# Reworking the tail of the last token block in a raw-Bass sandwich kernel: low-part work split between GpSimd and VectorE, the final h2 slice, its GELU and its hi/lo split in token halves, and the closing layer norm reordered

A Trainium2 kernel in raw Bass, reviewed for correctness before it was run.

## The reference

~~~python
import numpy as np
import jax
import jax.numpy as jnp
def _softmax(x, axis=-1):
    return jax.nn.softmax(x, axis=axis)
def _gelu(x):
    return jax.nn.gelu(x, approximate=True)
def _silu(x):
    return jax.nn.silu(x)
def _sigmoid(x):
    return jax.nn.sigmoid(x)
def _layernorm(x, axis=-1, eps=1e-05):
    m = jnp.mean(x, axis=axis, keepdims=True)
    v = jnp.var(x, axis=axis, keepdims=True)
    return (x - m) / jnp.sqrt(v + eps)
def _scatter_add(tgt, idx, src, axis=0):
    return tgt.at[idx].add(src)
def _segment_sum(src, seg, n):
    return jax.ops.segment_sum(src, seg, n)
kernel_name = 'mk_sandwich_d1_jaxref_r8_614a85'
def setup_inputs(seed: int=0):
    np.random.seed(seed)
    _w = jnp.asarray
    def _L0_attn_setup():
        import jax, jax.numpy as jnp
        import numpy as np
        DIM = 128
        key = jax.random.key(seed)
        kx, kw = jax.random.split(key)
        x = jax.random.normal(kx, (4, 256, DIM), dtype=jnp.float32)
        W_qkv = jax.random.normal(kw, (3 * DIM, DIM), dtype=jnp.float32) * DIM ** (-0.5)
        return {'x': x, 'W_qkv': W_qkv}
    _L0_attn_in = _L0_attn_setup()
    def _L0_ffn_setup():
        import jax, jax.numpy as jnp
        import numpy as np
        D_IN, D_HID = (128, 512)
        def _ternary(key, shape):
            return jax.random.randint(key, shape, -1, 2).astype(jnp.float32)
        def _tlin(x, w, s):
            return jnp.einsum('bsi,oi->bso', x, w) * s
        key = jax.random.key(seed)
        ks = jax.random.split(key, 12)
        inv = lambda fan: 1.0 / np.sqrt(fan).astype(np.float32)
        return {'x': jax.random.normal(ks[0], (4, 256, D_IN), dtype=jnp.float32), 'w1_w': _ternary(ks[1], (D_HID, D_IN)), 'w1_s': jax.random.uniform(ks[2], (D_HID,), dtype=jnp.float32) * inv(D_IN), 'w2_w': _ternary(ks[3], (D_HID, D_IN)), 'w2_s': jax.random.uniform(ks[4], (D_HID,), dtype=jnp.float32) * inv(D_IN), 'h1_w': _ternary(ks[5], (D_HID, D_HID)), 'h1_s': jax.random.uniform(ks[6], (D_HID,), dtype=jnp.float32) * inv(D_HID), 'h2_w': _ternary(ks[7], (D_HID, D_HID)), 'h2_s': jax.random.uniform(ks[8], (D_HID,), dtype=jnp.float32) * inv(D_HID), 'w3_w': _ternary(ks[9], (D_IN, D_HID)), 'w3_s': jax.random.uniform(ks[10], (D_IN,), dtype=jnp.float32) * inv(D_HID)}
    _L0_ffn_in = _L0_ffn_setup()
    _d = {'L0_attn_x': _L0_attn_in['x'], 'L0_attn_W_qkv': _L0_attn_in['W_qkv'], 'L0_ffn_w1_w': _L0_ffn_in['w1_w'], 'L0_ffn_w1_s': _L0_ffn_in['w1_s'], 'L0_ffn_w2_w': _L0_ffn_in['w2_w'], 'L0_ffn_w2_s': _L0_ffn_in['w2_s'], 'L0_ffn_h1_w': _L0_ffn_in['h1_w'], 'L0_ffn_h1_s': _L0_ffn_in['h1_s'], 'L0_ffn_h2_w': _L0_ffn_in['h2_w'], 'L0_ffn_h2_s': _L0_ffn_in['h2_s'], 'L0_ffn_w3_w': _L0_ffn_in['w3_w'], 'L0_ffn_w3_s': _L0_ffn_in['w3_s']}
    _x0 = _d['L0_attn_x']
    _d['L0_attn_x'] = jax.random.normal(jax.random.fold_in(jax.random.key(seed), 1), (8, 256, 128), dtype=_x0.dtype)
    del _x0
    return _d
def reference(L0_attn_x, L0_attn_W_qkv, L0_ffn_w1_w, L0_ffn_w1_s, L0_ffn_w2_w, L0_ffn_w2_s, L0_ffn_h1_w, L0_ffn_h1_s, L0_ffn_h2_w, L0_ffn_h2_s, L0_ffn_w3_w, L0_ffn_w3_s):
    def _L0_attn_ref(x, W_qkv):
        import jax, jax.numpy as jnp
        import numpy as np
        DIM = 128
        qkv = jnp.einsum('bnd,ed->bne', x, W_qkv)
        B, N, _ = qkv.shape
        qkv = qkv.reshape(B, N, 3, DIM).transpose(2, 0, 1, 3)
        q, k, v = (qkv[0], qkv[1], qkv[2])
        scale = DIM ** (-0.5)
        attn = jnp.einsum('bnd,bmd->bnm', q * scale, k)
        attn = jax.nn.softmax(attn, axis=-1)
        out = jnp.einsum('bnm,bmd->bnd', attn, v)
        return out
    def _L0_ffn_ref(x, w1_w, w1_s, w2_w, w2_s, h1_w, h1_s, h2_w, h2_s, w3_w, w3_s):
        import jax, jax.numpy as jnp
        import numpy as np
        D_IN, D_HID = (128, 512)
        def _ternary(key, shape):
            return jax.random.randint(key, shape, -1, 2).astype(jnp.float32)
        def _tlin(x, w, s):
            return jnp.einsum('bsi,oi->bso', x, w) * s
        h = jax.nn.silu(_tlin(x, w1_w, w1_s)) * _tlin(x, w2_w, w2_s)
        h = jax.nn.gelu(_tlin(h, h1_w, h1_s), approximate=False)
        h = jax.nn.gelu(_tlin(h, h2_w, h2_s), approximate=False)
        return _tlin(h, w3_w, w3_s)
    x = L0_attn_x
    x = x + _layernorm(_L0_attn_ref(_layernorm(x, axis=-1), L0_attn_W_qkv), axis=-1)
    x = x + _layernorm(_L0_ffn_ref(_layernorm(x, axis=-1), L0_ffn_w1_w, L0_ffn_w1_s, L0_ffn_w2_w, L0_ffn_w2_s, L0_ffn_h1_w, L0_ffn_h1_s, L0_ffn_h2_w, L0_ffn_h2_s, L0_ffn_w3_w, L0_ffn_w3_s), axis=-1)
    return x
_drawn_inputs = setup_inputs
def setup_inputs(seed=0):
    import zlib
    import numpy as np
    out = dict(_drawn_inputs(seed))
    spreads = {}
    factors = {}
    for name, (base, spread) in spreads.items():
        noise = np.random.default_rng([zlib.crc32(name.encode()), seed]).standard_normal(out[name].shape)
        drawn = base * np.exp(spread * noise) if base else spread * noise
        out[name] = jnp.asarray(drawn.astype(out[name].dtype))
    for name, factor in factors.items():
        out[name] = (out[name] * factor).astype(out[name].dtype)
    return out
~~~

## The kernel before

This version passed the check below.

Parts that the change does not touch are left out, as marked.

~~~python
from contextlib import ExitStack
import numpy as np
import concourse.bass as bass
from concourse import mybir
P = 128
BATCHES, SEQ, D = 8, 256, 128
HID = 512
TILES = BATCHES * SEQ // P
TB = 4
TOK = TB * P
BLOCKS = TILES // TB
LAST = BLOCKS - 1
KT = HID // P
EPS = 1e-5
SCALE = float(D) ** -0.5
WARM = (8, 10, 6, 4, 6, 4, 10, 4)
S_W1, S_W2, S_H1, S_H2, S_W3 = 0, KT, 2 * KT, 3 * KT, 4 * KT
N_SCALES = 4 * KT + 1
def sandwich_kernel(nc, x, w_attn, w12, h1, h2, w3, scales, out):
    f32, f32r = mybir.dt.float32, mybir.dt.float32r
    ACT, ALU = mybir.ActivationFunctionType, mybir.AluOpType
    AX = mybir.AxisListType.X
# ... lines 23 to 25 left out
    with ctx:
        def sb(name, shape, dt=f32):
            return ctx.enter_context(nc.sbuf_tensor(name, shape, dt))
        def bank(name):
            return ctx.enter_context(nc.psum_tensor(name, [P, 512], f32))
        def sem(name):
            return ctx.enter_context(nc.semaphore(name))
# ... lines 33 to 52 left out
        FLAG_GROUPS = ((W12, H1 + 1), (H2, W3 + 1))
# ... lines 54 to 77 left out
        silu1 = sb("silu1", [P, 2, TOK])
        act_full = sb("act_full", [P, 4, TOK])
        a1_hi, a1_lo = sb("a1_hi", [P, KT, TOK], f32r), sb("a1_lo", [P, KT, TOK], f32r)
        a2_hi, a2_lo = sb("a2_hi", [P, KT, TOK], f32r), sb("a2_lo", [P, KT, TOK], f32r)
        a3_hi, a3_lo = sb("a3_hi", [P, KT, TOK], f32r), sb("a3_lo", [P, KT, TOK], f32r)
        yT = sb("yT", [P, TOK])
        F = [bank(f"F{i}") for i in range(4)]
        A = [bank(f"A{i}") for i in range(4)]
        x_loaded = [sem(f"x_loaded{b}") for b in range(BLOCKS)]
        wa_loaded, w12_loaded, sc_loaded = sem("wa_loaded"), sem("w12_loaded"), sem("sc_loaded")
        h1_loaded, h2_loaded, w3_loaded = sem("h1_loaded"), sem("h2_loaded"), sem("w3_loaded")
        warm_ready = sem("warm_ready")
        zeroed, ident_ready = sem("zeroed"), sem("ident_ready")
        qk_summed, qk_copied, qk_split, qk_ready = sem("qk_summed"), sem("qk_copied"), sem("qk_split"), sem("qk_ready")
        wv_split, wv_ready = sem("wv_split"), sem("wv_ready")
        w12_split, w12_ready = sem("w12_split"), sem("w12_ready")
        h1_split, h1_ready = sem("h1_split"), sem("h1_ready")
        h2_split, h2_ready = sem("h2_split"), sem("h2_ready")
        w3_split, w3_ready = sem("w3_split"), sem("w3_ready")
        lo_sums_ready, flags_in_psum, flags_ready = sem("lo_sums_ready"), sem("flags_in_psum"), sem("flags_ready")
        chain = sem("vector_chain")
        x1_shifted = sem("x1_shifted")
        var_ready = [sem(f"var_ready{i}") for i in range(4)]
        rstd_ready = [sem(f"rstd_ready{i}") for i in range(4)]
        xn_ready, xT_in_psum, xT_hi_ready, xT_ready = sem("xn_ready"), sem("xT_in_psum"), sem("xT_hi_ready"), sem("xT_ready")
        gT_in_psum, gT_hi_ready, gT_ready = sem("gT_in_psum"), sem("gT_hi_ready"), sem("gT_ready")
        v_in_psum, v_hi_ready, v_ready = sem("v_in_psum"), sem("v_hi_ready"), sem("v_ready")
        scores_ready, max_ready, probs_ready, sums_ready = sem("scores_ready"), sem("max_ready"), sem("probs_ready"), sem("sums_ready")
        pT_in_psum, pT_hi_ready, pT_ready = sem("pT_in_psum"), sem("pT_hi_ready"), sem("pT_ready")
        oT_in_psum, oT_ready = sem("oT_in_psum"), sem("oT_ready")
        o_in_psum, x1_ready, xn2_ready = sem("o_in_psum"), sem("x1_ready"), sem("xn2_ready")
        x2T_in_psum, x2T_hi_ready, x2T_ready = sem("x2T_in_psum"), sem("x2T_hi_ready"), sem("x2T_ready")
        up_in_psum, silu_ready, a1_full, a1_hi_ready, a1_lo_dve = sem("up_in_psum"), sem("silu_ready"), sem("a1_full"), sem("a1_hi_ready"), sem("a1_lo_dve")
        a1_lo_pool = sem("a1_lo_pool")
        h1_in_psum, a2_full, a2_hi_ready, a2_lo_pool, a2_lo_dve = (
            sem("h1_in_psum"), sem("a2_full"), sem("a2_hi_ready"), sem("a2_lo_pool"), sem("a2_lo_dve"))
        h2_in_psum, a3_full, a3_hi_ready, a3_lo_pool, a3_lo_dve = (
            sem("h2_in_psum"), sem("a3_full"), sem("a3_hi_ready"), sem("a3_lo_pool"), sem("a3_lo_dve"))
        yT_in_psum, yT_ready, y_in_psum = sem("yT_in_psum"), sem("yT_ready"), sem("y_in_psum")
        y_shift_ready, yn_ready, out_ready, out_stored = sem("y_shift_ready"), sem("yn_ready"), sem("out_ready"), sem("out_stored")
        def a1_lo_done(b, o):
            return (a1_lo_pool, POOL_A1 * b + o + 1) if o < POOL_A1 else (a1_lo_dve, (KT - POOL_A1) * b + o - POOL_A1 + 1)
        def a2_lo_done(b, o):
            return (a2_lo_pool, POOL_A2 * b + o + 1) if o < POOL_A2 else (a2_lo_dve, (KT - POOL_A2) * b + o - POOL_A2 + 1)
        def a3_lo_done(b, o):
            return (a3_lo_pool, POOL_A3 * b + o + 1) if o < POOL_A3 else (a3_lo_dve, (KT - POOL_A3) * b + o - POOL_A3 + 1)
        block = ctx.enter_context(nc.Block())
        @block.sync
        def _(sp):
            def load_x(b):
                sp.dma_start(xs[:, TB * b:TB * (b + 1), :].rearrange("p (g j) d -> p g (j d)", j=2),
                             x_view[:, 2 * b:2 * b + 2, :]).then_inc(x_loaded[b], 16)
            load_x(0)
            sp.dma_start(wa_raw[:, :], w_attn).then_inc(wa_loaded, 16)
            load_x(1)
            sp.dma_start(w12_raw[:, :], w12).then_inc(w12_loaded, 16)
            sp.dma_start(sc[:, :], scales).then_inc(sc_loaded, 16)
            sp.dma_start(h1_raw[:, :, :], h1.rearrange("(k p) o -> p k o", p=P)).then_inc(h1_loaded, 16)
            load_x(2)
            sp.dma_start(h2_raw[:, :, :], h2.rearrange("(k p) o -> p k o", p=P)).then_inc(h2_loaded, 16)
            load_x(3)
            sp.dma_start(w3_raw[:, :], w3).then_inc(w3_loaded, 16)
            for b in range(LAST):
                sp.wait_ge(out_ready, b + 1)
                sp.dma_start(out_view[:, 2 * b:2 * b + 2, :],
                             outs[:, TB * b:TB * (b + 1), :].rearrange("p (g j) d -> p g (j d)", j=2)).then_inc(out_stored, 16)
            for g in range(2):
                sp.wait_ge(out_ready, BLOCKS + g)
                sp.dma_start(out_view[:, 2 * LAST + g, :],
                             outs[:, TB * LAST + 2 * g:TB * LAST + 2 * g + 2, :].rearrange("p j d -> p (j d)")).then_inc(out_stored, 16)
            sp.wait_ge(out_stored, 16 * (BLOCKS + 1))
        @block.gpsimd
        def _(pool):
# ... lines 151 to 157 left out
            def rsqrt(ln, b):
                pool.wait_ge(var_ready[ln], b + 1)
                nc.gpsimd.tensor_tensor(rstd[:, ln, :], ve[:, ln, :], minus_half[:, :], ALU.pow).then_inc(rstd_ready[ln], 1)
            def lo_part(b, o, dst, hi, hi_sem, full_sem, done):
                pool.wait_ge(hi_sem, KT * b + o + 1)
                pool.wait_ge(full_sem, KT * b + o + 1)
                nc.gpsimd.tensor_tensor(dst[:, o, :], act_full[:, o, :], hi[:, o, :].bitcast(f32), ALU.subtract).then_inc(done, 1)
            def last_add(b):
                pool.wait_ge(yn_ready, TB * (b + 1))
# ... lines 167 to 169 left out
            def weights_lo(lo, raw, hi, split, n, done):
                pool.wait_ge(split, n)
                nc.gpsimd.tensor_tensor(lo, raw, hi.bitcast(f32), ALU.subtract).then_inc(done, 1)
            def h2_weights_lo(slices):
                for k in slices:
                    weights_lo(h2_lo[:, k, :], h2_raw[:, k, :], h2_hi[:, k, :], h2_split, k + 1, h2_ready)
            rsqrt(LN_X, 0)
            weights_lo(w12_lo[:, :], w12_raw[:, :], w12_hi[:, :], w12_split, 1, w12_ready)
# ... lines 178 to 181 left out
                weights_lo(h1_lo[:, k, :], h1_raw[:, k, :], h1_hi[:, k, :], h1_split, k + 1, h1_ready)
            rsqrt(LN_O, 0)
            h2_weights_lo((0, 1))
            rsqrt(LN_X1, 0)
            h2_weights_lo((2, 3))
            weights_lo(w3_lo[:, :], w3_raw[:, :], w3_hi[:, :], w3_split, 1, w3_ready)
            for o in range(POOL_A1):
                lo_part(0, o, a1_lo, a1_hi, a1_hi_ready, a1_full, a1_lo_pool)
            rsqrt(LN_X, 2)
            for b in range(BLOCKS):
                if b > 0:
                    rsqrt(LN_Y, b - 1)
                for o in range(POOL_A2):
                    lo_part(b, o, a2_lo, a2_hi, a2_hi_ready, a2_full, a2_lo_pool)
                if b + 1 < BLOCKS:
                    rsqrt(LN_O, b + 1)
                if b + 3 < BLOCKS:
                    rsqrt(LN_X, b + 3)
                if b + 1 < BLOCKS:
                    rsqrt(LN_X1, b + 1)
                if b > 0:
                    last_add(b - 1)
                for o in range(POOL_A3):
                    lo_part(b, o, a3_lo, a3_hi, a3_hi_ready, a3_full, a3_lo_pool)
                if b + 1 < BLOCKS:
                    for o in range(POOL_A1):
                        lo_part(b + 1, o, a1_lo, a1_hi, a1_hi_ready, a1_full, a1_lo_pool)
            for g in range(2):
                pool.wait_ge(var_ready[LN_Y], BLOCKS + g)
                nc.gpsimd.tensor_tensor(rstd[:, LN_Y, 2 * g:2 * g + 2], ve[:, LN_Y, 2 * g:2 * g + 2],
                                        minus_half[:, 0:2], ALU.pow).then_inc(rstd_ready[LN_Y], 1)
        @block.scalar
        def _(act):
            def hi_from_psum(dst, src, ready, n, done):
                act.wait_ge(ready, n)
                nc.scalar.activation(dst, src, ACT.Copy).then_inc(done, 1)
            def exps(b):
                for t in range(TB):
                    g, j = divmod(t, 2)
                    if j == 0:
                        act.wait_ge(max_ready, 2 * b + g + 1)
                    if b > 0 and t == 0:
                        act.wait_ge(pT_in_psum, 2 * b)
                        act.wait_ge(x1_ready, b)
                    nc.scalar.activation(probs[:, t, :], S_BANK[g][:, j * SEQ:(j + 1) * SEQ], ACT.Exp,
                                         bias=neg_max[:, t:t + 1], accum_out=sums[:, t:t + 1]).then_inc(probs_ready, 1)
            def front(b, part):
                if part == 0:
                    if b > 0:
                        act.wait_ge(scores_ready, 2 * b)
                    hi_from_psum(xT_hi[:, :], A[1][:, :], xT_in_psum, b + 1, xT_hi_ready)
                else:
                    hi_from_psum(gT_hi[:, :], A[1][:, :], gT_in_psum, b + 1, gT_hi_ready)
                    if b > 0:
                        act.wait_ge(oT_in_psum, b)
                    hi_from_psum(v_hi[:, :, :], A[2][:, :], v_in_psum, b + 1, v_hi_ready)
            def probs_hi(b):
                for g in range(2):
                    if b > 0 and g == 0:
                        act.wait_ge(oT_in_psum, b)
                    hi_from_psum(pT_hi[:, g, :], PT_BANK[g][:, :], pT_in_psum, 2 * b + g + 1, pT_hi_ready)
            def attention_T(b):
                act.wait_ge(oT_in_psum, b + 1)
                if b > 0:
                    act.wait_ge(o_in_psum, b)
                nc.scalar.activation(oT[:, :], A[0][:, :], ACT.Copy).then_inc(oT_ready, 1)
            def x2T(b):
                if b > 0:
                    act.wait_ge(up_in_psum, KT * b)
                hi_from_psum(x2T_hi[:, :], A[3][:, :], x2T_in_psum, b + 1, x2T_hi_ready)
            def silus(b, slices):
                for o in slices:
                    act.wait_ge(up_in_psum, KT * b + o + 1)
                    if KT * b + o >= 2:
                        act.wait_ge(a1_full, KT * b + o - 1)
                    nc.scalar.activation(silu1[:, o % 2, :], F[2 * (o % 2)][:, :], ACT.Silu,
                                         scale=sc[:, S_W1 + o:S_W1 + o + 1]).then_inc(silu_ready, 1)
            def gelu(b, o, first_scale, in_psum, slot_free, done):
                act.wait_ge(in_psum, KT * b + o + 1)
                act.wait_ge(*slot_free)
                nc.scalar.activation(act_full[:, o, :], F[o][:, :], ACT.Gelu,
                                     scale=sc[:, first_scale + o:first_scale + o + 1]).then_inc(done, 1)
            def gelu1(b, o):
                gelu(b, o, S_H1, h1_in_psum, a1_lo_done(b, o), a2_full)
            def gelu2(b, o):
                gelu(b, o, S_H2, h2_in_psum, a2_lo_done(b, o), a3_full)
            def scaled_yT(b):
                act.wait_ge(yT_in_psum, b + 1)
                if b > 0:
                    act.wait_ge(y_in_psum, b)
                nc.scalar.activation(yT[:, :], A[1][:, :], ACT.Copy, scale=sc[:, S_W3:S_W3 + 1]).then_inc(yT_ready, 1)
            def y_normalised(b):
                act.wait_ge(y_shift_ready, b + 1)
                if b > 0:
                    act.wait_ge(out_ready, b)
                for t in range(TB):
                    nc.scalar.activation(y_n[:, t, :], A[2][:, t * D:(t + 1) * D], ACT.Identity,
                                         bias=y_shift[:, t:t + 1], scale=rstd[:, LN_Y, t:t + 1]).then_inc(yn_ready, 1)
            def weights_hi(dst, raw, loaded, split):
                act.wait_ge(loaded, 16)
                nc.scalar.activation(dst, raw, ACT.Copy).then_inc(split, 1)
            def sum_of_lo(n, lo, ready, count):
                act.wait_ge(ready, count)
                if n > 0:
                    act.wait_ge(lo_sums_ready, n)
                nc.scalar.activation(lo_abs[:, 0:LO_COLUMNS[n]], lo, ACT.Abs,
                                     accum_out=lo_sums[:, n:n + 1]).then_inc(lo_sums_ready, 1)
            LO_COLUMNS = (2 * HID, KT * HID, KT * HID, KT * D)
            S_BANK = (A[3], A[0])
            PT_BANK = (A[3], A[1])
            act.wait_ge(qk_summed, 1)
            nc.scalar.activation(qk[:, :], F[0][:, 0:D], ACT.Copy, scale=SCALE).then_inc(qk_copied, 1)
            act.wait_ge(sc_loaded, 16)
            def h1_weights_hi(slices):
                for k in slices:
                    weights_hi(h1_hi[:, k, :], h1_raw[:, k, :], h1_loaded, h1_split)
# ... lines 298 to 314 left out
            silus(0, range(KT))
            sum_of_lo(H2, h2_lo[:, :, :].rearrange("p k o -> p (k o)"), h2_ready, KT)
            sum_of_lo(W3, w3_lo[:, :], w3_ready, 1)
            for b in range(BLOCKS):
# ... lines 319 to 326 left out
                gelu1(b, 3)
                if b + 2 < BLOCKS:
                    front(b + 2, 0)
                if b > 0:
                    y_normalised(b - 1)
                gelu2(b, 0)
                gelu2(b, 1)
                gelu2(b, 2)
                if b + 2 < BLOCKS:
                    front(b + 2, 1)
                if b + 1 < BLOCKS:
                    x2T(b + 1)
                gelu2(b, 3)
                if b + 1 < BLOCKS:
                    silus(b + 1, (0, 1))
                if b < LAST:
                    scaled_yT(b)
                    silus(b + 1, (2, 3))
            for g in range(2):
                c = slice(g * SEQ, (g + 1) * SEQ)
                act.wait_ge(yT_in_psum, BLOCKS + g)
                if g == 0:
                    act.wait_ge(y_in_psum, LAST)
                nc.scalar.activation(yT[:, c], A[(1, 3)[g]][:, c], ACT.Copy, scale=sc[:, S_W3:S_W3 + 1]).then_inc(yT_ready, 1)
        @block.vector
        def _(dve):
            links = [0]
            def link(ins):
                links[0] += 1
                ins.then_inc(chain, 1)
                dve.wait_ge(chain, links[0])
            def lo_part(dst, full, hi, hi_sem, n, done):
                dve.wait_ge(hi_sem, n)
                nc.vector.tensor_tensor(dst, full, hi.bitcast(f32), ALU.subtract).then_inc(done, 1)
            def statistics(ln, tiles):
                for t in range(TB):
                    last = nc.vector.bn_stats(stats[:, ln, t, :], tiles(t))
                link(last)
                for t in range(TB):
                    last = nc.vector.bn_aggr(mv[:, ln, t, :], stats[:, ln, t, :])
                link(last)
            def x_statistics(b):
                dve.wait_ge(x_loaded[b], 16)
                statistics(LN_X, lambda t: xs[:, TB * b + t, :])
                nc.vector.tensor_scalar(ve[:, LN_X, :], mv[:, LN_X, :, 1], EPS, None, ALU.add).then_inc(var_ready[LN_X], 1)
            def x_normalised(b):
                if b > 0:
                    dve.wait_ge(xT_in_psum, b)
                normalise(b, LN_X, lambda t: xs[:, TB * b + t, :], xn, xn_ready)
            def normalise(b, ln, src, dst, done):
                dve.wait_ge(rstd_ready[ln], b + 1)
                for t in range(TB):
                    nc.vector.tensor_scalar(dst[:, t, :], src(t), mv[:, ln, t, 0:1], rstd[:, ln, t:t + 1],
                                            ALU.subtract, ALU.mult).then_inc(done, 1)
            def maxima(b, batches):
                for g in batches:
                    s = (A[3], A[0])[g]
                    dve.wait_ge(scores_ready, 2 * b + g + 1)
                    if b > 0 and g == 0:
                        dve.wait_ge(probs_ready, TB * b)
                    nc.vector.tensor_reduce(neg_max[:, 2 * g:2 * g + 2], s[:, :].rearrange("p (j m) -> p j m", j=2),
                                            AX, ALU.max, negate=True).then_inc(max_ready, 1)
# ... lines 389 to 393 left out
            def probs_lo(b):
                dve.wait_ge(probs_ready, TB * (b + 1))
                nc.vector.scalar_tensor_tensor(eps_s2[:, :], sums[:, :], EPS, sums[:, :], ALU.mult, ALU.mult).then_inc(sums_ready, 1)
                for g, s in enumerate((A[3], A[1])):
                    lo_part(pT_lo[:, g, :], s[:, :], pT_hi[:, g, :], pT_hi_ready, 2 * b + g + 1, pT_ready)
            def attention_out(b):
                dve.wait_ge(o_in_psum, b + 1)
                o = lambda t: A[3][:, t * D:(t + 1) * D]
                statistics(LN_O, o)
                dve.wait_ge(sums_ready, b + 1)
                nc.vector.tensor_tensor(ve[:, LN_O, :], mv[:, LN_O, :, 1], eps_s2[:, :], ALU.add).then_inc(var_ready[LN_O], 1)
            def x1_block(b):
                o = lambda t: A[3][:, t * D:(t + 1) * D]
                dve.wait_ge(rstd_ready[LN_O], b + 1)
                for t in range(TB):
                    last = nc.vector.scalar_tensor_tensor(x1[:, TB * b + t, :], o(t), rstd[:, LN_O, t:t + 1], xs[:, TB * b + t, :],
                                                          ALU.mult, ALU.add)
                last.then_inc(x1_ready, 1)
                nc.vector.tensor_tensor(o_shift[:, TB * b:TB * (b + 1)], mv[:, LN_O, :, 0], rstd[:, LN_O, :], ALU.mult)
                dve.wait_ge(x1_ready, b + 1)
                x1t = lambda t: x1[:, TB * b + t, :]
                statistics(LN_X1, x1t)
                nc.vector.tensor_scalar(ve[:, LN_X1, :], mv[:, LN_X1, :, 1], EPS, None, ALU.add).then_inc(var_ready[LN_X1], 1)
            def x1_normalised(b):
                if b > 0:
                    dve.wait_ge(x2T_in_psum, b)
                normalise(b, LN_X1, lambda t: x1[:, TB * b + t, :], xn2, xn2_ready)
            def x2T_part(b):
                lo_part(x2T_lo[:, :], A[3][:, :], x2T_hi[:, :], x2T_hi_ready, b + 1, x2T_ready)
            def gated(b, o):
                dve.wait_ge(silu_ready, KT * b + o + 1)
                if b > 0:
                    dve.wait_ge(*a3_lo_done(b - 1, o))
                nc.vector.scalar_tensor_tensor(act_full[:, o, :], F[2 * (o % 2) + 1][:, :], sc[:, S_W2 + o:S_W2 + o + 1],
                                               silu1[:, o % 2, :], ALU.mult, ALU.mult).then_inc(a1_full, 1)
                act_hi(b, o, a1_hi, a1_full, a1_hi_ready, h1_in_psum, KT * b)
            def act_hi(b, o, hi, full_sem, hi_sem, used_sem, used):
                if b > 0 and o == 0:
                    dve.wait_ge(used_sem, used)
                dve.wait_ge(full_sem, KT * b + o + 1)
                nc.vector.tensor_copy(hi[:, o, :], act_full[:, o, :]).then_inc(hi_sem, 1)
            def a2_parts(b, o):
                act_hi(b, o, a2_hi, a2_full, a2_hi_ready, h2_in_psum, KT * b)
                if o >= POOL_A2:
                    act_lo(b, o, a2_lo, a2_hi, a2_hi_ready, a2_full, a2_lo_dve)
            def a3_parts(b, o):
                act_hi(b, o, a3_hi, a3_full, a3_hi_ready, yT_in_psum, b)
                if o >= POOL_A3:
                    act_lo(b, o, a3_lo, a3_hi, a3_hi_ready, a3_full, a3_lo_dve)
            def act_lo(b, o, dst, hi, hi_sem, full_sem, done):
                dve.wait_ge(full_sem, KT * b + o + 1)
                lo_part(dst[:, o, :], act_full[:, o, :], hi[:, o, :], hi_sem, KT * b + o + 1, done)
            def gates(b, slices):
                for o in slices:
                    gated(b, o)
                for o in slices:
                    if o >= POOL_A1:
                        act_lo(b, o, a1_lo, a1_hi, a1_hi_ready, a1_full, a1_lo_dve)
            def y_statistics(b):
                dve.wait_ge(y_in_psum, b + 1)
                if b > 0:
                    dve.wait_ge(yn_ready, TB * b)
                statistics(LN_Y, lambda t: A[2][:, t * D:(t + 1) * D])
                nc.vector.tensor_scalar(ve[:, LN_Y, :], mv[:, LN_Y, :, 1], EPS, None, ALU.add).then_inc(var_ready[LN_Y], 1)
            def y_shifts(b):
                dve.wait_ge(rstd_ready[LN_Y], b + 1)
                link(nc.vector.tensor_tensor(y_shift[:, :], mv[:, LN_Y, :, 0], rstd[:, LN_Y, :], ALU.mult))
                nc.vector.scalar_tensor_tensor(y_shift[:, :], y_shift[:, :], -1.0, o_shift[:, TB * b:TB * (b + 1)],
                                               ALU.mult, ALU.subtract).then_inc(y_shift_ready, 1)
            def shift_x1(b):
                for t in range(TB):
                    nc.vector.tensor_scalar(x1[:, TB * b + t, :], x1[:, TB * b + t, :], o_shift[:, TB * b + t:TB * b + t + 1],
                                            None, ALU.subtract).then_inc(x1_shifted, 1)
            def last_out(g):
                y = lambda t: A[(2, 0)[g]][:, t * D:(t + 1) * D]
                tiles = (2 * g, 2 * g + 1)
                dve.wait_ge(y_in_psum, BLOCKS + g)
                for t in tiles:
                    last = nc.vector.bn_stats(stats[:, LN_Y, t, :], y(t))
                link(last)
                for t in tiles:
                    last = nc.vector.bn_aggr(mv[:, LN_Y, t, :], stats[:, LN_Y, t, :])
                link(last)
                c = slice(2 * g, 2 * g + 2)
                nc.vector.tensor_scalar(ve[:, LN_Y, c], mv[:, LN_Y, c, 1], EPS, None, ALU.add).then_inc(var_ready[LN_Y], 1)
                for t in tiles:
                    last = nc.vector.tensor_scalar(outs[:, TB * LAST + t, :], y(t), mv[:, LN_Y, t, 0:1], None, ALU.subtract)
                link(last)
                dve.wait_ge(rstd_ready[LN_Y], BLOCKS + g)
                dve.wait_ge(x1_shifted, TB)
                for t in tiles:
                    last = nc.vector.scalar_tensor_tensor(outs[:, TB * LAST + t, :], outs[:, TB * LAST + t, :], rstd[:, LN_Y, t:t + 1],
                                                          x1[:, TB * LAST + t, :], ALU.mult, ALU.add)
                last.then_inc(out_ready, 1)
            def copy_flags(group, source):
                dve.wait_ge(flags_in_psum, group + 1)
                c = slice(*FLAG_GROUPS[group])
                nc.vector.tensor_copy(flags[0:1, c], source[0:1, c]).then_inc(flags_ready, 1)
            x_statistics(0)
            dve.wait_ge(wa_loaded, 16)
            nc.vector.tensor_copy(wv_hi[:, :], wa_raw[:, 2 * D:3 * D]).then_inc(wv_split, 1)
            lo_part(wv_lo[:, :], wa_raw[:, 2 * D:3 * D], wv_hi[:, :], wv_split, 1, wv_ready)
            x_normalised(0)
            dve.wait_ge(qk_copied, 1)
            nc.vector.tensor_copy(qk_hi[:, :], qk[:, :]).then_inc(qk_split, 1)
            lo_part(qk_lo[:, :], qk[:, :], qk_hi[:, :], qk_split, 1, qk_ready)
            xT_part(0)
            x_statistics(1)
# ... lines 502 to 516 left out
            for b in range(BLOCKS):
# ... lines 518 to 521 left out
                if b > 0:
                    y_shifts(b - 1)
                if b == LAST:
                    shift_x1(b)
                if b == 0:
# ... lines 527 to 538 left out
                    xT_part(b + 2)
                if b + 1 < BLOCKS:
                    x1_block(b + 1)
                a3_parts(b, 0)
                if b + 1 < BLOCKS:
                    x1_normalised(b + 1)
                a3_parts(b, 1)
                a3_parts(b, 2)
                if b + 2 < BLOCKS:
                    gv_part(b + 2)
                if b + 1 < BLOCKS:
                    x2T_part(b + 1)
                a3_parts(b, 3)
                if b + 1 < BLOCKS:
                    gates(b + 1, (0, 1))
                if b + 2 < BLOCKS:
                    maxima(b + 2, (0,))
                if b + 1 < BLOCKS:
                    gates(b + 1, (2, 3))
                if b + 2 < BLOCKS:
                    maxima(b + 2, (1,))
            for g in range(2):
                last_out(g)
        @block.tensor
        def _(pe):
            def product(out, terms):
                last = None
                for n, (w_hi, w_lo, x_hi, x_lo) in enumerate(terms):
                    for m, (w, v) in enumerate(((w_hi, x_hi), (w_hi, x_lo), (w_lo, x_hi))):
                        last = nc.tensor.matmul(out, w, v, start=(n == 0 and m == 0), stop=(n == len(terms) - 1 and m == 2))
                return last
            def ffn_product(n, groups, hi_ready=None, lo_ready=None):
                last_slice = len(groups[0][1]) - 1
                for k in range(last_slice + 1):
# ... lines 573 to 654 left out
            def x2_transposes(b):
# ... lines 656 to 658 left out
                last.then_inc(x2T_in_psum, 1)
            def up(b, slices):
                pe.wait_ge(x2T_ready, b + 1)
                for o in slices:
                    if o >= 2:
                        pe.wait_ge(a1_full, KT * b + o - 1)
                    elif b > 0:
                        pe.wait_ge(a3_full, KT * (b - 1) + 2 * o + 2)
                    columns = [slice(m * HID + o * P, m * HID + (o + 1) * P) for m in range(2)]
                    ffn_product(W12, [(F[2 * (o % 2) + m][:, :], [(w12_hi[:, c], w12_lo[:, c], x2T_hi[:, :], x2T_lo[:, :])])
                                      for m, c in enumerate(columns)])[-1].then_inc(up_in_psum, 1)
            def hidden(b, slices, flag_n, w_hi, w_lo, x_hi, x_lo, bank_free, hi_sem, lo_done, done):
                groups = []
                for o in slices:
                    pe.wait_ge(*bank_free(o))
                    c = slice(o * P, (o + 1) * P)
                    groups.append((F[o][:, :], [(w_hi[:, k, c], w_lo[:, k, c], x_hi[:, k, :], x_lo[:, k, :]) for k in range(KT)]))
                first = slices[0] == 0
                for last in ffn_product(flag_n, groups, (lambda k: (hi_sem, KT * b + k + 1)) if first else None,
                                        (lambda k: lo_done(b, k)) if first else None):
                    last.then_inc(done, 1)
            def down(b):
                pe.wait_ge(gT_ready, min(b + 3, BLOCKS))
                ffn_product(W3, [(A[1][:, :], [(w3_hi[:, k * D:(k + 1) * D], w3_lo[:, k * D:(k + 1) * D], a3_hi[:, k, :], a3_lo[:, k, :])
                                               for k in range(KT)])],
                            lambda k: (a3_hi_ready, KT * b + k + 1), lambda k: a3_lo_done(b, k))[0].then_inc(yT_in_psum, 1)
            def last_down(g):
                c = slice(g * SEQ, (g + 1) * SEQ)
                ffn_product(W3, [(A[(1, 3)[g]][:, c], [(w3_hi[:, k * D:(k + 1) * D], w3_lo[:, k * D:(k + 1) * D],
                                                        a3_hi[:, k, c], a3_lo[:, k, c]) for k in range(KT)])],
                            (lambda k: (a3_hi_ready, KT * LAST + k + 1)) if g == 0 else None,
                            (lambda k: a3_lo_done(LAST, k)) if g == 0 else None)[0].then_inc(yT_in_psum, 1)
            def last_y_transposes(g):
                pe.wait_ge(yT_ready, BLOCKS + g)
                for t in (2 * g, 2 * g + 1):
                    last = nc.tensor.transpose(A[(2, 0)[g]][:, t * P:(t + 1) * P], yT[:, t * P:(t + 1) * P], ident[:, :])
                last.then_inc(y_in_psum, 1)
            def y_transposes(b):
                pe.wait_ge(yT_ready, b + 1)
                pe.wait_ge(v_ready, min(b + 3, BLOCKS))
                for t in range(TB):
                    last = nc.tensor.transpose(A[2][:, t * P:(t + 1) * P], yT[:, t * P:(t + 1) * P], ident[:, :])
                last.then_inc(y_in_psum, 1)
            def h1_layer(b, slices):
                hidden(b, slices, H1, h1_hi, h1_lo, a1_hi, a1_lo, lambda o: (a1_full, KT * b + 3 + o // 2),
                       a1_hi_ready, a1_lo_done, h1_in_psum)
            def h2_layer(b, slices):
                hidden(b, slices, H2, h2_hi, h2_lo, a2_hi, a2_lo, lambda o: (a2_full, KT * b + o + 1),
                       a2_hi_ready, a2_lo_done, h2_in_psum)
            def keep_warm(n):
                for _ in range(n):
# ... lines 710 to 738 left out
            for b in range(BLOCKS):
# ... lines 740 to 752 left out
                    attention_transposes(b + 1)
                if b == 0:
                    read_flag(H2)
                    read_flag(W3)
                if b + 2 < BLOCKS:
                    front_transposes(b + 2)
                h2_layer(b, (0, 1))
                h2_layer(b, (2,))
                if b + 2 < BLOCKS:
                    front_projections(b + 2)
                if b + 1 < BLOCKS:
                    x2_transposes(b + 1)
                h2_layer(b, (3,))
                if b + 1 < BLOCKS:
                    up(b + 1, (0, 1))
                if b < LAST:
                    down(b)
                if b + 2 < BLOCKS:
                    front_scores(b + 2, (0,))
                if b + 1 < BLOCKS:
                    up(b + 1, (2, 3))
                if b + 2 < BLOCKS:
                    front_scores(b + 2, (1,))
            last_down(0)
            last_down(1)
            last_y_transposes(0)
            last_y_transposes(1)
def kernel(**inputs):
    import concourse.bacc as bacc
    from concourse.bass_utils import run_bass_kernel_spmd
    a = {name: np.asarray(value) for name, value in inputs.items()}
    w_qkv = a["L0_attn_W_qkv"]
    arrays = {
        "x": a["L0_attn_x"],
        "w_attn": np.concatenate([w_qkv[:D], w_qkv[D:2 * D], w_qkv[2 * D:].T], axis=1),
        "w12": np.concatenate([a["L0_ffn_w1_w"].T, a["L0_ffn_w2_w"].T], axis=1),
# ... lines 789 to 795 left out
    args = [nc.dram_tensor(name, v.shape, mybir.dt.from_np(v.dtype), kind="ExternalInput").ap() for name, v in arrays.items()]
    out = nc.dram_tensor("out", (BATCHES, SEQ, D), mybir.dt.float32, kind="ExternalOutput").ap()
    sandwich_kernel(nc, *args, out)
    result = run_bass_kernel_spmd(nc, [arrays], core_ids=[0])
    return result.results[0]["out"]
~~~

## The change

The change shortens the serial tail after the last block. In that block GpSimd hands one low-part slice of `a2` and one of `a3` to VectorE. The last output slice of the h2 layer, its GELU and its hi/lo split are done in two halves of 256 tokens, so ScalarE and VectorE can start on the first half while TensorE computes the second. The closing layer norm is split into `last_statistics` and `last_out`, so VectorE gathers the second half's statistics while GpSimd computes the first half's reciprocal root.

~~~diff
--- before.py
+++ after.py
@@ -95,9 +95,9 @@
         h2_split, h2_ready = sem("h2_split"), sem("h2_ready")
         w3_split, w3_ready = sem("w3_split"), sem("w3_ready")
         lo_sums_ready, flags_in_psum, flags_ready = sem("lo_sums_ready"), sem("flags_in_psum"), sem("flags_ready")
         chain = sem("vector_chain")
-        x1_shifted = sem("x1_shifted")
+        x1_shifted, y_centred = sem("x1_shifted"), sem("y_centred")
         var_ready = [sem(f"var_ready{i}") for i in range(4)]
         rstd_ready = [sem(f"rstd_ready{i}") for i in range(4)]
         xn_ready, xT_in_psum, xT_hi_ready, xT_ready = sem("xn_ready"), sem("xT_in_psum"), sem("xT_hi_ready"), sem("xT_ready")
         gT_in_psum, gT_hi_ready, gT_ready = sem("gT_in_psum"), sem("gT_hi_ready"), sem("gT_ready")
@@ -114,14 +114,16 @@
         h2_in_psum, a3_full, a3_hi_ready, a3_lo_pool, a3_lo_dve = (
             sem("h2_in_psum"), sem("a3_full"), sem("a3_hi_ready"), sem("a3_lo_pool"), sem("a3_lo_dve"))
         yT_in_psum, yT_ready, y_in_psum = sem("yT_in_psum"), sem("yT_ready"), sem("y_in_psum")
         y_shift_ready, yn_ready, out_ready, out_stored = sem("y_shift_ready"), sem("yn_ready"), sem("out_ready"), sem("out_stored")
+        def on_pool(b, slices):
+            return slices - (b == LAST)
         def a1_lo_done(b, o):
             return (a1_lo_pool, POOL_A1 * b + o + 1) if o < POOL_A1 else (a1_lo_dve, (KT - POOL_A1) * b + o - POOL_A1 + 1)
         def a2_lo_done(b, o):
-            return (a2_lo_pool, POOL_A2 * b + o + 1) if o < POOL_A2 else (a2_lo_dve, (KT - POOL_A2) * b + o - POOL_A2 + 1)
+            return (a2_lo_pool, POOL_A2 * b + o + 1) if o < on_pool(b, POOL_A2) else (a2_lo_dve, (KT - POOL_A2) * b + o - on_pool(b, POOL_A2) + 1)
         def a3_lo_done(b, o):
-            return (a3_lo_pool, POOL_A3 * b + o + 1) if o < POOL_A3 else (a3_lo_dve, (KT - POOL_A3) * b + o - POOL_A3 + 1)
+            return (a3_lo_pool, POOL_A3 * b + o + 1) if o < on_pool(b, POOL_A3) else (a3_lo_dve, (KT - POOL_A3) * b + o - on_pool(b, POOL_A3) + 1)
         block = ctx.enter_context(nc.Block())
         @block.sync
         def _(sp):
             def load_x(b):
@@ -190,9 +192,9 @@
             rsqrt(LN_X, 2)
             for b in range(BLOCKS):
                 if b > 0:
                     rsqrt(LN_Y, b - 1)
-                for o in range(POOL_A2):
+                for o in range(on_pool(b, POOL_A2)):
                     lo_part(b, o, a2_lo, a2_hi, a2_hi_ready, a2_full, a2_lo_pool)
                 if b + 1 < BLOCKS:
                     rsqrt(LN_O, b + 1)
                 if b + 3 < BLOCKS:
@@ -200,9 +202,9 @@
                 if b + 1 < BLOCKS:
                     rsqrt(LN_X1, b + 1)
                 if b > 0:
                     last_add(b - 1)
-                for o in range(POOL_A3):
+                for o in range(on_pool(b, POOL_A3)):
                     lo_part(b, o, a3_lo, a3_hi, a3_hi_ready, a3_full, a3_lo_pool)
                 if b + 1 < BLOCKS:
                     for o in range(POOL_A1):
                         lo_part(b + 1, o, a1_lo, a1_hi, a1_hi_ready, a1_full, a1_lo_pool)
@@ -335,14 +337,22 @@
                 if b + 2 < BLOCKS:
                     front(b + 2, 1)
                 if b + 1 < BLOCKS:
                     x2T(b + 1)
-                gelu2(b, 3)
+                if b < LAST:
+                    gelu2(b, 3)
                 if b + 1 < BLOCKS:
                     silus(b + 1, (0, 1))
                 if b < LAST:
                     scaled_yT(b)
                     silus(b + 1, (2, 3))
+            for g in range(2):
+                c = slice(g * SEQ, (g + 1) * SEQ)
+                act.wait_ge(h2_in_psum, KT * BLOCKS + g)
+                if g == 0:
+                    act.wait_ge(*a2_lo_done(LAST, KT - 1))
+                nc.scalar.activation(act_full[:, KT - 1, c], F[KT - 1][:, c], ACT.Gelu,
+                                     scale=sc[:, S_H2 + KT - 1:S_H2 + KT]).then_inc(a3_full, 1)
             for g in range(2):
                 c = slice(g * SEQ, (g + 1) * SEQ)
                 act.wait_ge(yT_in_psum, BLOCKS + g)
                 if g == 0:
@@ -433,14 +443,19 @@
                 dve.wait_ge(full_sem, KT * b + o + 1)
                 nc.vector.tensor_copy(hi[:, o, :], act_full[:, o, :]).then_inc(hi_sem, 1)
             def a2_parts(b, o):
                 act_hi(b, o, a2_hi, a2_full, a2_hi_ready, h2_in_psum, KT * b)
-                if o >= POOL_A2:
+                if o >= on_pool(b, POOL_A2):
                     act_lo(b, o, a2_lo, a2_hi, a2_hi_ready, a2_full, a2_lo_dve)
             def a3_parts(b, o):
                 act_hi(b, o, a3_hi, a3_full, a3_hi_ready, yT_in_psum, b)
-                if o >= POOL_A3:
+                if o >= on_pool(b, POOL_A3):
                     act_lo(b, o, a3_lo, a3_hi, a3_hi_ready, a3_full, a3_lo_dve)
+            def last_a3_parts(g):
+                o, c, n = KT - 1, slice(g * SEQ, (g + 1) * SEQ), KT * BLOCKS + g
+                dve.wait_ge(a3_full, n)
+                nc.vector.tensor_copy(a3_hi[:, o, c], act_full[:, o, c]).then_inc(a3_hi_ready, 1)
+                lo_part(a3_lo[:, o, c], act_full[:, o, c], a3_hi[:, o, c], a3_hi_ready, n, a3_lo_dve)
             def act_lo(b, o, dst, hi, hi_sem, full_sem, done):
                 dve.wait_ge(full_sem, KT * b + o + 1)
                 lo_part(dst[:, o, :], act_full[:, o, :], hi[:, o, :], hi_sem, KT * b + o + 1, done)
             def gates(b, slices):
@@ -463,9 +478,9 @@
             def shift_x1(b):
                 for t in range(TB):
                     nc.vector.tensor_scalar(x1[:, TB * b + t, :], x1[:, TB * b + t, :], o_shift[:, TB * b + t:TB * b + t + 1],
                                             None, ALU.subtract).then_inc(x1_shifted, 1)
-            def last_out(g):
+            def last_statistics(g):
                 y = lambda t: A[(2, 0)[g]][:, t * D:(t + 1) * D]
                 tiles = (2 * g, 2 * g + 1)
                 dve.wait_ge(y_in_psum, BLOCKS + g)
                 for t in tiles:
@@ -477,12 +492,14 @@
                 c = slice(2 * g, 2 * g + 2)
                 nc.vector.tensor_scalar(ve[:, LN_Y, c], mv[:, LN_Y, c, 1], EPS, None, ALU.add).then_inc(var_ready[LN_Y], 1)
                 for t in tiles:
                     last = nc.vector.tensor_scalar(outs[:, TB * LAST + t, :], y(t), mv[:, LN_Y, t, 0:1], None, ALU.subtract)
-                link(last)
+                last.then_inc(y_centred, 1)
+            def last_out(g):
                 dve.wait_ge(rstd_ready[LN_Y], BLOCKS + g)
+                dve.wait_ge(y_centred, g + 1)
                 dve.wait_ge(x1_shifted, TB)
-                for t in tiles:
+                for t in (2 * g, 2 * g + 1):
                     last = nc.vector.scalar_tensor_tensor(outs[:, TB * LAST + t, :], outs[:, TB * LAST + t, :], rstd[:, LN_Y, t:t + 1],
                                                           x1[:, TB * LAST + t, :], ALU.mult, ALU.add)
                 last.then_inc(out_ready, 1)
             def copy_flags(group, source):
@@ -547,17 +564,23 @@
                 if b + 2 < BLOCKS:
                     gv_part(b + 2)
                 if b + 1 < BLOCKS:
                     x2T_part(b + 1)
-                a3_parts(b, 3)
+                if b < LAST:
+                    a3_parts(b, 3)
+                else:
+                    last_a3_parts(0)
+                    last_a3_parts(1)
                 if b + 1 < BLOCKS:
                     gates(b + 1, (0, 1))
                 if b + 2 < BLOCKS:
                     maxima(b + 2, (0,))
                 if b + 1 < BLOCKS:
                     gates(b + 1, (2, 3))
                 if b + 2 < BLOCKS:
                     maxima(b + 2, (1,))
+            for g in range(2):
+                last_statistics(g)
             for g in range(2):
                 last_out(g)
         @block.tensor
         def _(pe):
@@ -681,14 +704,20 @@
                 pe.wait_ge(gT_ready, min(b + 3, BLOCKS))
                 ffn_product(W3, [(A[1][:, :], [(w3_hi[:, k * D:(k + 1) * D], w3_lo[:, k * D:(k + 1) * D], a3_hi[:, k, :], a3_lo[:, k, :])
                                                for k in range(KT)])],
                             lambda k: (a3_hi_ready, KT * b + k + 1), lambda k: a3_lo_done(b, k))[0].then_inc(yT_in_psum, 1)
+            def last_h2_slice(g):
+                c, o = slice(g * SEQ, (g + 1) * SEQ), slice((KT - 1) * P, KT * P)
+                pe.wait_ge(a2_full, KT * BLOCKS)
+                ffn_product(H2, [(F[KT - 1][:, c], [(h2_hi[:, k, o], h2_lo[:, k, o], a2_hi[:, k, c], a2_lo[:, k, c])
+                                                    for k in range(KT)])])[0].then_inc(h2_in_psum, 1)
             def last_down(g):
                 c = slice(g * SEQ, (g + 1) * SEQ)
                 ffn_product(W3, [(A[(1, 3)[g]][:, c], [(w3_hi[:, k * D:(k + 1) * D], w3_lo[:, k * D:(k + 1) * D],
                                                         a3_hi[:, k, c], a3_lo[:, k, c]) for k in range(KT)])],
-                            (lambda k: (a3_hi_ready, KT * LAST + k + 1)) if g == 0 else None,
-                            (lambda k: a3_lo_done(LAST, k)) if g == 0 else None)[0].then_inc(yT_in_psum, 1)
+                            lambda k: (a3_hi_ready, KT * LAST + k + 1 + (g if k == KT - 1 else 0)),
+                            lambda k: (a3_lo_dve, a3_lo_done(LAST, k)[1] + g) if k == KT - 1 else a3_lo_done(LAST, k),
+                            )[0].then_inc(yT_in_psum, 1)
             def last_y_transposes(g):
                 pe.wait_ge(yT_ready, BLOCKS + g)
                 for t in (2 * g, 2 * g + 1):
                     last = nc.tensor.transpose(A[(2, 0)[g]][:, t * P:(t + 1) * P], yT[:, t * P:(t + 1) * P], ident[:, :])
@@ -761,9 +790,10 @@
                 if b + 2 < BLOCKS:
                     front_projections(b + 2)
                 if b + 1 < BLOCKS:
                     x2_transposes(b + 1)
-                h2_layer(b, (3,))
+                if b < LAST:
+                    h2_layer(b, (3,))
                 if b + 1 < BLOCKS:
                     up(b + 1, (0, 1))
                 if b < LAST:
                     down(b)
@@ -772,8 +802,10 @@
                 if b + 1 < BLOCKS:
                     up(b + 1, (2, 3))
                 if b + 2 < BLOCKS:
                     front_scores(b + 2, (1,))
+            last_h2_slice(0)
+            last_h2_slice(1)
             last_down(0)
             last_down(1)
             last_y_transposes(0)
             last_y_transposes(1)
~~~

## The check

The check is the build for the chip, then a run in the instruction-level simulator with its race detector on. The run must end, and the outputs must be finite and agree with the reference within bounds. The ways it can end:

A. it passes
B. a data race: two accesses to the same memory (SBUF, PSUM or DRAM) that nothing orders, a PSUM bank conflict among them
C. a semaphore race: a wait that different increments can meet, or an increment or clear that is not ordered with a wait and can change what the wait sees
D. deadlock or hang: instructions wait on each other for ever, whether the build finds the cycle, the simulator stops, or the run times out
E. NaN or inf turns up in an output or on the way
F. wrong values: finite, but they differ from the reference by more than the check allows
G. a read of memory that was never written or still holds another tile's data, or an access out of bounds
H. the build refuses the kernel: no space, an operand or instruction that the hardware rules do not allow, or a check of the builder such as low-precision accumulation
I. the chip stops the program with an error

## The review, before the run

**PSUM bank F[3] (least trusted).** `last_h2_slice(g)` writes `F[KT - 1][:, c]`, with `c` as columns 0–255 for g=0 and 256–511 for g=1. An fp32 bank holds 512 columns, so both halves lie in one bank and on all four quadrants.

`h2_in_psum` stands at 12 after three blocks and at 15 after slices 0, 1 and 2 of the last block. `last_h2_slice(0)` makes it 16 and `last_h2_slice(1)` makes it 17.

ScalarE waits `act.wait_ge(h2_in_psum, KT * BLOCKS + g)`, which is 16 for g=0. It then reads `F[KT - 1][:, 0:256]`.

TensorE's only visible wait before g=1 is `pe.wait_ge(a2_full, KT * BLOCKS)`, already met for g=0. No `hi_ready` or `lo_ready` is passed. TensorE therefore streams at least four k-slices of matmuls into columns 256–511 while ScalarE reads columns 0–255.

ScalarE's other wait, `a2_lo_done(LAST, KT - 1)`, was met before h2 began its last slice. Nothing orders the read with the second half's writes.

The Trainium skill's PSUM page says a TensorE write and a ScalarE read in the same bank and quadrant collide even at disjoint columns. Ordering must be by bank, not by address. The neighbouring code obeys this: `last_down` uses `A[(1, 3)[g]]` and `last_y_transposes` uses `A[(2, 0)[g]]`, one bank per half. The old slice 3 was read only after the whole bank was finished.

**Accumulation bits in F[3].** The g=1 group's start clears bits for the whole bank, but the g=0 group has finished and its data stays. Safe.

**a2 counts.** Let P be `POOL_A2`. In the last block GpSimd does P−1 slices and VectorE the rest. The VectorE target for slice 3 is 3(4−P)+3−(P−1)+1 = 3(4−P)+(5−P), which equals its increments. `a2_parts` and the pool loop use the same `on_pool`. This needs P≥1, which the existing pool loops suggest, although the constants are not shown.

**a3 counts.** `a3_full` and `a3_hi_ready` reach 15, then 16 and 17, matching `n = KT * BLOCKS + g`. With P now `POOL_A3`, `a3_lo_dve` before the halves is 3(4−P)+(4−P). Each half adds one, and `last_down` asks for `a3_lo_done(LAST, k)[1] + g`. Slice 3 is always VectorE's in the last block.

**act_full slice 3.** ScalarE overwrites it after `a2_lo_done(LAST, 3)`. VectorE's hi copy precedes that low part, so both readers are done. The g=1 GELU writes columns disjoint from those VectorE reads for g=0.

**Deadlock.** VectorE's extra low parts wait on the same `a2_full` or `a3_full` value that `act_hi` already waits on. `last_statistics(1)` needs `y_in_psum` 5, which comes from `last_down(1)` and ScalarE. Neither waits for `last_out(0)`. No cycle.

**Closing norm.** `var_ready[LN_Y]` and `rstd_ready[LN_Y]` reach 4 and 5, as awaited. `y_centred` has one increment per half, from VectorE in order, and is awaited at g+1. `ve`, `rstd`, `stats` and `outs` are disjoint by half. The statistics read A[2] while the second transposes write A[0], which is a different bank.

**Shapes and numerics.** The 256-column matmuls fit one bank, and the slice and scale indices are right. Sums keep the same terms, so no drift is expected.

Chances: A 11%, B 80%, C 1%, D 3%, E 1%, F 2%, G 1%, H 1%, I 0%.

Forecast: B

## The result

The version failed with a data race.

~~~text
PsumBankConflict: PSUM bank conflict (core 0): Activation READ(F3) and the earlier PE WRITE(F3) both use PSUM bank 3, partitions 0-31, and nothing orders them: the earlier instruction is PE instruction #657 and engine Activation is only synchronized with PE instructions through #649. Two engines may not access one 2048-byte PSUM bank within the same 32-partition quadrant at the same time, reads included and whether or not their bytes overlap (here partitions 0-127 on PE and 0-127 on Activation): the bank is one single-ported RAM per partition and the hardware does not arbitrate. On trn2 the NEFF runs to completion and NRT reports TRAINIUM_NC_ERROR_TYPE_PSUM_COLLISION (NRT_EXEC_COMPLETED_WITH_ERR, code 1004), a colliding read can return corrupted data and a colliding Activation or DVE write is mostly dropped; measured for every pairing of a PE write, an Activation read or write and a DVE read or write in one block, clean across quadrants and across banks. Order the two with a semaphore wait, or put them on different banks. (neuron-cc's scheduler fences such pairs, in a pass concourse does not run; Tile serializes the accesses to each PSUM bank.)
Prior Instruction I-2389 :  PE Matmult out=[dt.float32@F3_set+256:[[512, 128], [1, 256]]] in=[dt.float32r@a2_lo_set+1792:[[2048, 128], [1, 256]], dt.float32r@h2_hi_set+1920:[[2048, 128], [1, 128]]] start_tensor_calc=False stop_tensor_calc=True tile_size=(128, 128) tile_position=(0, 0)  update:S[h2_in_psum]++1
Current Instruction I-551 : ACT Activation wait:S[a2_lo_dve]>=5 out=[dt.float32@act_full_set+1536:[[2048, 128], [1, 256]]] in=[dt.float32@F3_set:[[512, 128], [1, 256]], 0, dt.float32@sc_set+15:[[17, 128], [1, 1]], 0] func=ActivationFunctionType.Gelu  update:S[a3_full]++1
~~~

## The repair

A later version passed the same check. Against the failing version:

~~~diff
--- before.py
+++ after.py
@@ -344,26 +344,26 @@
                     silus(b + 1, (0, 1))
                 if b < LAST:
                     scaled_yT(b)
                     silus(b + 1, (2, 3))
             for g in range(2):
                 c = slice(g * SEQ, (g + 1) * SEQ)
                 act.wait_ge(h2_in_psum, KT * BLOCKS + g)
                 if g == 0:
                     act.wait_ge(*a2_lo_done(LAST, KT - 1))
-                nc.scalar.activation(act_full[:, KT - 1, c], F[KT - 1][:, c], ACT.Gelu,
+                nc.scalar.activation(act_full[:, KT - 1, c], (F[3], A[3])[g][:, c], ACT.Gelu,
                                      scale=sc[:, S_H2 + KT - 1:S_H2 + KT]).then_inc(a3_full, 1)
             for g in range(2):
                 c = slice(g * SEQ, (g + 1) * SEQ)
                 act.wait_ge(yT_in_psum, BLOCKS + g)
                 if g == 0:
                     act.wait_ge(y_in_psum, LAST)
-                nc.scalar.activation(yT[:, c], A[(1, 3)[g]][:, c], ACT.Copy, scale=sc[:, S_W3:S_W3 + 1]).then_inc(yT_ready, 1)
+                nc.scalar.activation(yT[:, c], A[(1, 0)[g]][:, c], ACT.Copy, scale=sc[:, S_W3:S_W3 + 1]).then_inc(yT_ready, 1)
         @block.vector
         def _(dve):
             links = [0]
             def link(ins):
                 links[0] += 1
                 ins.then_inc(chain, 1)
                 dve.wait_ge(chain, links[0])
             def lo_part(dst, full, hi, hi_sem, n, done):
                 dve.wait_ge(hi_sem, n)
@@ -474,19 +474,19 @@
                 dve.wait_ge(rstd_ready[LN_Y], b + 1)
                 link(nc.vector.tensor_tensor(y_shift[:, :], mv[:, LN_Y, :, 0], rstd[:, LN_Y, :], ALU.mult))
                 nc.vector.scalar_tensor_tensor(y_shift[:, :], y_shift[:, :], -1.0, o_shift[:, TB * b:TB * (b + 1)],
                                                ALU.mult, ALU.subtract).then_inc(y_shift_ready, 1)
             def shift_x1(b):
                 for t in range(TB):
                     nc.vector.tensor_scalar(x1[:, TB * b + t, :], x1[:, TB * b + t, :], o_shift[:, TB * b + t:TB * b + t + 1],
                                             None, ALU.subtract).then_inc(x1_shifted, 1)
             def last_statistics(g):
-                y = lambda t: A[(2, 0)[g]][:, t * D:(t + 1) * D]
+                y = lambda t: (A[2], F[0])[g][:, t * D:(t + 1) * D]
                 tiles = (2 * g, 2 * g + 1)
                 dve.wait_ge(y_in_psum, BLOCKS + g)
                 for t in tiles:
                     last = nc.vector.bn_stats(stats[:, LN_Y, t, :], y(t))
                 link(last)
                 for t in tiles:
                     last = nc.vector.bn_aggr(mv[:, LN_Y, t, :], stats[:, LN_Y, t, :])
                 link(last)
                 c = slice(2 * g, 2 * g + 2)
@@ -702,31 +702,31 @@
                     last.then_inc(done, 1)
             def down(b):
                 pe.wait_ge(gT_ready, min(b + 3, BLOCKS))
                 ffn_product(W3, [(A[1][:, :], [(w3_hi[:, k * D:(k + 1) * D], w3_lo[:, k * D:(k + 1) * D], a3_hi[:, k, :], a3_lo[:, k, :])
                                                for k in range(KT)])],
                             lambda k: (a3_hi_ready, KT * b + k + 1), lambda k: a3_lo_done(b, k))[0].then_inc(yT_in_psum, 1)
             def last_h2_slice(g):
                 c, o = slice(g * SEQ, (g + 1) * SEQ), slice((KT - 1) * P, KT * P)
                 pe.wait_ge(a2_full, KT * BLOCKS)
-                ffn_product(H2, [(F[KT - 1][:, c], [(h2_hi[:, k, o], h2_lo[:, k, o], a2_hi[:, k, c], a2_lo[:, k, c])
+                ffn_product(H2, [((F[3], A[3])[g][:, c], [(h2_hi[:, k, o], h2_lo[:, k, o], a2_hi[:, k, c], a2_lo[:, k, c])
                                                     for k in range(KT)])])[0].then_inc(h2_in_psum, 1)
             def last_down(g):
                 c = slice(g * SEQ, (g + 1) * SEQ)
-                ffn_product(W3, [(A[(1, 3)[g]][:, c], [(w3_hi[:, k * D:(k + 1) * D], w3_lo[:, k * D:(k + 1) * D],
+                ffn_product(W3, [(A[(1, 0)[g]][:, c], [(w3_hi[:, k * D:(k + 1) * D], w3_lo[:, k * D:(k + 1) * D],
                                                         a3_hi[:, k, c], a3_lo[:, k, c]) for k in range(KT)])],
                             lambda k: (a3_hi_ready, KT * LAST + k + 1 + (g if k == KT - 1 else 0)),
                             lambda k: (a3_lo_dve, a3_lo_done(LAST, k)[1] + g) if k == KT - 1 else a3_lo_done(LAST, k),
                             )[0].then_inc(yT_in_psum, 1)
             def last_y_transposes(g):
                 pe.wait_ge(yT_ready, BLOCKS + g)
                 for t in (2 * g, 2 * g + 1):
-                    last = nc.tensor.transpose(A[(2, 0)[g]][:, t * P:(t + 1) * P], yT[:, t * P:(t + 1) * P], ident[:, :])
+                    last = nc.tensor.transpose((A[2], F[0])[g][:, t * P:(t + 1) * P], yT[:, t * P:(t + 1) * P], ident[:, :])
                 last.then_inc(y_in_psum, 1)
             def y_transposes(b):
                 pe.wait_ge(yT_ready, b + 1)
                 pe.wait_ge(v_ready, min(b + 3, BLOCKS))
                 for t in range(TB):
                     last = nc.tensor.transpose(A[2][:, t * P:(t + 1) * P], yT[:, t * P:(t + 1) * P], ident[:, :])
                 last.then_inc(y_in_psum, 1)
             def h1_layer(b, slices):
                 hidden(b, slices, H1, h1_hi, h1_lo, a1_hi, a1_lo, lambda o: (a1_full, KT * b + 3 + o // 2),
~~~

## Which parts matter

Each of these was run through the same check:

- only the part of the repair at lines 711 to 711 (from `ffn_product(H2, [(F[KT - 1][:, c], [(h2_hi[:, k, o], h2_lo[:, k, o], a`) of the failing version: gave wrong values ("output 0 (8, 256, 128): relative error 2.023e-01 (under 2e-2 is asked for); farthest at (7, 152, 18): -2.537552833557129 for 3.379802703857422")
- the repair without its part at lines 353 to 353 (from `nc.scalar.activation(act_full[:, KT - 1, c], F[KT - 1][:, c], ACT.Gelu`) of the failing version: gave wrong values ("output 0 (8, 256, 128): relative error 2.023e-01 (under 2e-2 is asked for); farthest at (7, 152, 18): -2.537552833557129 for 3.379802703857422")
- the repair without its part at lines 360 to 360 (from `nc.scalar.activation(yT[:, c], A[(1, 3)[g]][:, c], ACT.Copy, scale=sc[`) of the failing version: gave wrong values ("output 0 (8, 256, 128): relative error 2.631e-01 (under 2e-2 is asked for); farthest at (7, 248, 60): -8.80961799621582 for 0.21617579460144043")
- the repair without its part at lines 483 to 483 (from `y = lambda t: A[(2, 0)[g]][:, t * D:(t + 1) * D]`) of the failing version: gave wrong values ("output 0 (8, 256, 128): relative error 2.709e-01 (under 2e-2 is asked for); farthest at (7, 40, 10): -1.6520521640777588 for 4.1480584144592285")
- the repair without its part at lines 715 to 715 (from `ffn_product(W3, [(A[(1, 3)[g]][:, c], [(w3_hi[:, k * D:(k + 1) * D], w`) of the failing version: failed with a data race ("PsumBankConflict: PSUM bank conflict (core 0): PE WRITE(A3) and the earlier Activation READ(A3) both use PSUM bank 7, partitions 0-31, and nothing orders them: the earlier instruction is Activation instruction #123 and engine PE is only synchronized with Activation instructions through #122. Two engines may not access one 2048-byte PSUM bank within the same 32-partition quadrant at the same time, reads included and whether or not their bytes overlap (here partitions 0-127 on Activation and 0-127 on PE): the bank is one single-ported RAM per partition and")
- the repair without its part at lines 723 to 723 (from `last = nc.tensor.transpose(A[(2, 0)[g]][:, t * P:(t + 1) * P], yT[:, t`) of the failing version: gave wrong values ("output 0 (8, 256, 128): relative error 2.717e-01 (under 2e-2 is asked for); farthest at (7, 156, 76): -0.7236969470977783 for 5.708209037780762")

## Why

**The cause.** `last_h2_slice(g)` puts both halves of the last h2 slice in one PSUM bank:

`ffn_product(H2, [(F[KT - 1][:, c], ...` with `c = slice(g * SEQ, (g + 1) * SEQ)`

Half 0 fills columns 0–255 of `F[3]` and half 1 fills columns 256–511. The only wait visible inside it is `pe.wait_ge(a2_full, KT * BLOCKS)`. Half 0 has already passed that wait, so TensorE goes straight from half 0 to half 1.

**The counts.** `h2_in_psum` is 12 after three blocks and 15 after slices 0 to 2 of the last block. Half 0 makes it 16 and half 1 makes it 17. ScalarE waits `act.wait_ge(h2_in_psum, KT * BLOCKS + g)`, which is 16 for g=0, then reads `F[KT - 1][:, 0:256]`. That wait covers half 0 only, and TensorE does not wait for the read before it writes half 1.

**The message.** The prior instruction writes `F3_set+256` with `stop_tensor_calc=True` and updates `h2_in_psum`. It is the closing matmul of half 1. The current instruction reads 256 columns from `F3_set` and is the GELU of half 0. Its wait `a2_lo_dve` ≥ 5 fits: 3(4−P)+(5−P)=5 gives `POOL_A2` = 3.

Activation is synchronised through PE #649 and the conflict is with #657, a gap of eight. That fits half 1 being four k-slices of two products each. The body of `ffn_product` is left out, so this reading is an inference.

**What the repair does.** Line 711 sends half 1 to `A[3]`, so ScalarE reads bank 3 while TensorE writes bank 7. Run alone, this line no longer ended in a race; it gave wrong values, because the GELU still read `F[3]` for g=1. Line 353 points the GELU at the new bank. Leaving only 353 out gave the same error, 2.023e-01.

Lines 715 and 360 follow from that move. `last_down(1)` used to write `A[3]`. It starts on k = 0 to 2, whose waits half 0 has already met, before its k = 3 wait covers the GELU of half 1. Without 715 the run reported exactly that: PE write of `A3` against an Activation read of `A3`, with PE synchronised through #122 and the read at #123. Line 360 makes the `yT` copy read where 715 writes; without it the values are wrong.

Lines 723 and 483 move the second transposes and their statistics from `A[0]` to `F[0]`. Leaving out either one gave wrong values, which shows only that writer and reader must agree. Leaving out both was not run. By reading, `pe.wait_ge(yT_ready, BLOCKS + g)` already puts ScalarE's read of `A[0]` before those transposes, so the pair may not be required.

**Cure or silence.** It is a cure. The concurrent accesses now sit in different banks, the overlap is kept, and the full repair passes. The repair keeps the other parts of the change (`on_pool`, the new counts, `y_centred`, the split into `last_statistics` and `last_out`).

**Not settled.** A wait in `last_h2_slice(1)` for `a3_full` to reach 16 should also order the two, at the cost of the overlap (not run). No run shows what values the failing version would have produced.

## On a chip

It would do harm wherever the two accesses overlap in time: the Trainium skill's PSUM page reports that a TensorE write and a ScalarE read of one bank and quadrant raise a collision error (status 1004) even at disjoint columns, and that colliding reads mostly return wrong data. Whether they overlap on every execution of this kernel is not shown, but nothing in the code prevents it.

## The review in hindsight

The review was right in both letter and place. The deciding step was to write out `h2_in_psum` as 15, 16, 17. That showed ScalarE's wait for 16 covers only `last_h2_slice(0)`, and the review then asked what holds back the second half: "TensorE's only visible wait before g=1 is `pe.wait_ge(a2_full, KT * BLOCKS)`, already met for g=0." It judged the order by bank rather than by column, and the tool names the same pair of accesses.

Its contrast with `last_down` and `last_y_transposes`, which already used one bank per half, pointed to the shape of the repair.

One step went slightly past the visible code. It said the `a2_lo_done(LAST, KT - 1)` wait "was met before h2 began its last slice", but the body of `ffn_product` is left out. The forecast does not depend on it, since that wait concerns VectorE and cannot order ScalarE after TensorE's second half.

## What to carry to other kernels

When one PSUM result is split into halves so that a reader can start early, give each half its own bank, or make the second writer wait for the first reader. Disjoint columns do not separate two engines within one bank and quadrant. After moving a half to another bank, check that the moved writes are ordered after that bank's earlier accesses by other engines; then find its next writer and check that its first matmul, not only a later k-slice, is ordered after the new reader. Move every reader together with its writer: here the one-sided moves that were run gave finite wrong values instead of a race, except the run without line 715, which ended in a race.
